# A change to a kernel

A Trainium2 kernel in raw Bass. Each change is traced through the code before it is run; then its result is given, and at the end why.

## The inputs

From the reference program:

~~~python
kernel_name = 'mk_xattn_ffn_d1_seqx_r8_2118c0'
~~~

The reference program's inputs, by name, type and shape:

~~~text
x: float32 [32, 64, 256]
ctx_512: float32 [32, 64, 64]
L0_ffn_router_w: float32 [64, 256]
L0_ffn_gate_up_proj: float32 [64, 128, 256]
L0_ffn_down_proj: float32 [64, 256, 64]
L0_ffn_shared_gate_w: float32 [64, 256]
L0_ffn_shared_up_w: float32 [64, 256]
L0_ffn_shared_down_w: float32 [256, 64]
L0_ffn_shared_expert_gate_w: float32 [1, 256]
~~~

## The kernel

This version passes the check below. Parts that the changes do not touch are left out, as marked.

~~~python
from contextlib import ExitStack
import concourse.bass as bass
from concourse import mybir
F32 = mybir.dt.float32
F32R = mybir.dt.float32r
BF16 = mybir.dt.bfloat16
I32 = mybir.dt.int32
U32 = mybir.dt.uint32
ALU = mybir.AluOpType
ACT = mybir.ActivationFunctionType
AX = mybir.AxisListType.X
P = 128
# ... lines 13 to 15 left out
T = B * S // P
# ... lines 17 to 50 left out
def live(s, lag, rounds):
    return not isinstance(s, int) or 0 <= s - lag < rounds
# ... lines 53 to 86 left out
            before=sb("before", [P, P], BF16),
# ... lines 88 to 103 left out
    before, ones, iota_e, list_base, dest = k["before"], k["ones"], k["iota_e"], k["list_base"], k["dest"]
# ... lines 105 to 249 left out
def route(nc, k, lists, ctx_):
    acc, w_fs, w_sd, mean, rstd, ident = k["acc"], k["w_fs"], k["w_sd"], k["mean"], k["rstd"], k["ident"]
    kvmask, pick, before, ones = k["kvmask"], k["pick"], k["before"], k["ones"]
    iota_e, list_base, dest, weights, chosen = k["iota_e"], k["list_base"], k["dest"], k["weights"], k["chosen"]
    esum = k["esum"]
    with ExitStack() as ctx:
# ... lines 256 to 261 left out
        UR, KV_DMAS = 4, 3
# ... lines 263 to 350 left out
        pe_l = Steps(sem("pe_l"), "logits")
        act_l = Steps(sem("act_l"), "logits")
# ... lines 353 to 360 left out
        pe_sh = Steps(sem("pe_sh"), "shared")
        dve_sh = Steps(sem("dve_sh"), "shared")
# ... lines 363 to 387 left out
        def _(act):
# ... lines 389 to 391 left out
            def load(s, u):
                if later(s, 1):
                    act.wait_ge(*pe_q.past(s - 1, "t"))
                x_t = acc[:, at(s), :].rearrange("p o (v g d) -> p g (o v) d", g=G, d=D)
                for c in range(2):
                    ins = nc.scalar.activation(q_tok[:, :, c, :].rearrange("p g (v d) -> p g v d", d=D), x_t,
                                               ACT.Identity, bias=shift[:, at(s)], scale=rstd[:, at(s)])
                ins.then_inc(*act_load.up("tokens"))
            def key_copy(s, u):
                act.wait_ge(*pe_key.past(s, "t"))
                if later(s, 2):
                    act.wait_ge(*dve_keys.past(s - 2, "spread"))
                nc.scalar.copy(key_t[u % 2][:, :], ps_key).then_inc(*act_key.up("copy"))
            def q_high(s, u):
                act.wait_ge(*pe_q.past(s, "t"))
                if later(s, 2):
                    act.wait_ge(*pe_t.past(s - 2, "t1"))
                    act.wait_ge(*pe_s.past(s - 2, "s3"))
                nc.scalar.copy(q_hi[u % 2][:, :, :, :], ps_qb).then_inc(*act_q.up("high"))
            def values(s, u):
                act.wait_ge(kv_loaded[u], (s - u) * (KV_DMAS * 16 // UR) + KV_DMAS * 16)
                if later(s, 2):
                    act.wait_ge(*pe_v.past(s - 2, "v1"))
                for c in range(2):
                    rows = slice(c * KS, (c + 1) * KS)
                    src = val_in[u][rows, :, :].rearrange("p b (v c d) -> p b v c d", c=2, d=D)[:, :, :, c, :]
                    ins = nc.scalar.copy(vals[u % 2][rows, :, c:KV:2, 0:D], src)
                ins.then_inc(*act_v.up("vals"))
            def exps(s, b):
                act.wait_ge(*pe_t.past(s, f"t{b}"))
                if later(s, 1):
                    act.wait_ge(*pe_v.past(s - 1, f"v{b}"))
                for h in range(2):
                    nc.scalar.activation(probs[b][:, 2 * h:2 * h + 2, :], ps_t[:, 2 * h:2 * h + 2, :],
                                         ACT.Exp, scale=SCALE).then_inc(*act_t.up(f"t{b}{'ab'[h]}"))
            def exps0(s, u):
                exps(s, 0)
            def exps1(s, u):
                exps(s, 1)
            def norm(s, u):
                act.wait_ge(*dve_mv.past(s, "mean"))
                nc.scalar.activation(ln_v[:, :], mv[:, 1:2], ACT.Ln, bias=eps[:, 0:1]).then_inc(*act_n.up("ln"))
                act.wait_ge(*act_n.past(s, "ln"))
                if later(s, 1):
                    act.wait_ge(*dve_n.past(s - 1, "shift"))
                nc.scalar.activation(rs2[:, :], ln_v[:, :], ACT.Exp, scale=-0.5).then_inc(*act_n.up("rstd"))
            def norm_row(s, u):
                act.wait_ge(*dve_n.past(s, "shift"))
                if later(s, UR):
                    act.wait_ge(scattered[u], (s - u) * (16 * TOPK // UR))
                nc.scalar.activation(row[u][:, 0:C], acc[:, at(s), :].rearrange("p o c -> p (o c)"),
                                     ACT.Identity, bias=shift2[:, 0:1], scale=rs_new[:, 0:1]
                                     ).then_inc(*act_row.up("row"))
            def h_copy(s, u):
                act.wait_ge(*pe_h.past(s, "h_t"))
                if later(s, 1):
                    act.wait_ge(*pe_l.past(s - 1, "logits"))
                nc.scalar.copy(h_t[:, :, :], ps_ht).then_inc(*act_h.up("h_t"))
            def logits(s, u):
                act.wait_ge(*pe_l.past(s, "logits"))
                if later(s, 1):
                    act.wait_ge(*dve_g.past(s - 1, "hid"))
                    act.wait_ge(*dve_lmax.past(s - 1, "nlmax"))
                nc.scalar.copy(lg[:, :], ps_lg).then_inc(*act_l.up("logits"))
            def gates(s, u):
                act.wait_ge(*act_l.past(s, "logits"))
                nc.scalar.activation(eg[:, 0:I], lg[:, E:E + I], ACT.Exp, scale=-1.0).then_inc(*act_g.up("e_gates"))
                nc.scalar.activation(eg[:, I:I + 1], lg[:, FS - 1:FS], ACT.Exp, scale=-1.0
                                     ).then_inc(*act_g.up("e_weight"))
                act.wait_ge(*act_g.past(s, "e_weight"))
                nc.scalar.activation(den[:, :], eg[:, :], ACT.Ln, bias=1.0).then_inc(*act_g.up("ln"))
                act.wait_ge(*act_g.past(s, "ln"))
                if later(s, 2):
                    act.wait_ge(*dve_sh.past(s - 2, "shared"))
                nc.scalar.activation(sig[u % 2][:, :], den[:, :], ACT.Exp, scale=-1.0).then_inc(*act_g.up("sig"))
            def choices(s, u):
                act.wait_ge(*dve_lmax.past(s, "nlmax"))
                if later(s, 1):
                    act.wait_ge(*dve_r.past(s - 1, "index"))
                nc.scalar.activation(ex[:, :], lg[:, 0:E], ACT.Exp, bias=nlmax[:, 0:1],
                                     accum_out=esum[:, at(s)]).then_inc(*act_e.up("exp"))
            def hid_copy(s, u):
                act.wait_ge(*pe_hid.past(s, "hid"))
                if later(s, 1):
                    act.wait_ge(*pe_sh.past(s - 1, "shared"))
                nc.scalar.copy(hid_t[:, :], ps_hid).then_inc(*act_hid.up("hid"))
            def step(s, u):
                if live(s, 1, T):
# ... lines 480 to 494 stand in the diff
                if live(s, 4, T):
                    norm(s - 4, (u - 4) % UR)
                    norm_row(s - 4, (u - 4) % UR)
                if live(s, 0, T):
                    load(s, u)
                if live(s, 1, T):
                    values(s - 1, (u - 1) % UR)
            pipelined(act, step, T, LAG, UR, 8)
        @block.tensor
        def _(pe):
            def key_t_(s, u):
                if later(s, 5):
                    pe.wait_ge(*act_hid.past(s - 5, "hid"))
                elif later(s, 1):
                    pe.wait_ge(*act_key.past(s - 1, "copy"))
                pe.wait_ge(*dve_load.past(s, "low"))
                pe.transpose(ps_key, key_hl[:, :, :].bitcast(F32), ident[:, :]).then_inc(*pe_key.up("t"))
            def q_t(s, u):
                if later(s, 1):
                    pe.wait_ge(*dve_q.past(s - 1, "low"))
                pe.wait_ge(*act_load.past(s, "tokens"))
                for g in range(G):
                    mm = pe.transpose(ps_q[:, g, :], q_tok[:, g, :, :], ident[:, :])
                mm.then_inc(*pe_q.up("t"))
            def scores(s, u, i):
                if i == 0:
                    pe.wait_ge(*dve_q.past(s, "low"))
                    pe.wait_ge(*dve_keys.past(s, "spread"))
                b, g2 = i // 2, i % 2
                if i >= 2:
                    pe.wait_ge(*dve_s.past(s, f"s{i - 2}"))
                elif later(s, 1):
                    pe.wait_ge(*dve_s.past(s - 1, f"s{i + 2}"))
                for part, q in ((0, q_hi[u % 2]), (1, q_lo[u % 2])):
                    mm = pe.matmul(ps_s[i % 2][:, :, :], q[:, b, 2 * g2:2 * g2 + 2, :],
                                   keys[u % 2][:, b, :, :], start=part == 0, stop=part == 1)
                mm.then_inc(*pe_s.up(f"s{i}"))
            def scores0(s, u):
                scores(s, u, 0)
            def scores1(s, u):
                scores(s, u, 1)
            def scores2(s, u):
                scores(s, u, 2)
            def scores3(s, u):
                scores(s, u, 3)
            def maxima_t(s, u):
                pe.wait_ge(*dve_s.past(s, "copy"))
                if later(s, 1):
                    pe.wait_ge(*dve_v.past(s - 1, "attn"))
                hold(pe, passed)
                pe.transpose(ps_max, negmax[:, :, :, :], ident[:, :]).then_inc(*pe_m.up("max"))
            def attend(s, u, b):
                if b == 0:
                    pe.wait_ge(*dve_m.past(s, "low"))
                if b == 1:
                    pe.wait_ge(*act_t.past(s, "t0b"))
                elif later(s, 1):
                    pe.wait_ge(*act_t.past(s - 1, "t1b"))
                for j in range(4):
                    kj = keys[u % 2][:, b, 2 * j:2 * j + 2, :]
                    o = ps_t[:, j, :]
                    pe.matmul(o, kj, q_hi[u % 2][:, b, :, :], start=True, stop=False)
                    pe.matmul(o, kj, q_lo[u % 2][:, b, :, :], start=False, stop=False)
                    for g2 in range(2):
                        c = (2 * b + g2) * KV + 2 * j
                        mm = pe.matmul(o[:, g2 * P:(g2 + 1) * P], pick[:, c:c + 2, :], negmax_t[:, :],
                                       start=False, stop=g2 == 1)
                mm.then_inc(*pe_t.up(f"t{b}"))
            def attend0(s, u):
                attend(s, u, 0)
            def attend1(s, u):
                attend(s, u, 1)
            def weigh(s, u, b):
                if b == 0:
                    pe.wait_ge(*act_v.past(s, "vals"))
                    pe.wait_ge(*dve_m.past(s, "low"))
                pe.wait_ge(*act_t.past(s, f"t{b}b"))
                for g2 in range(2):
                    for j in range(4):
                        mm = pe.matmul(ps_pv[:, 2 * b + g2, 2 * j:2 * j + 2, :],
                                       probs[b][:, j, g2 * P:(g2 + 1) * P], vals[u % 2][:, b, 2 * j:2 * j + 2, :],
                                       start=True, stop=True)
                mm.then_inc(*pe_v.up(f"v{b}"))
            def weigh0(s, u):
                weigh(s, u, 0)
            def weigh1(s, u):
                weigh(s, u, 1)
            def h_t_(s, u):
                pe.wait_ge(*act_row.past(s, "row"))
                if later(s, 1):
                    pe.wait_ge(*act_hid.past(s - 1, "hid"))
                if live(s, -4, T):
                    pe.wait_ge(*act_key.past(s + 4, "copy"))
                for c in range(CH):
                    mm = pe.transpose(ps_ht[:, c, :], row[u][:, c * P:(c + 1) * P], ident[:, :])
                mm.then_inc(*pe_h.up("h_t"))
            def logits(s, u):
                pe.wait_ge(*act_h.past(s, "h_t"))
                if later(s, 1):
                    pe.wait_ge(*dve_p.past(s - 1, "slot"))
                    pe.wait_ge(*dve_sh.past(s - 1, "shared"))
                for c in range(CH):
                    mm = pe.matmul(ps_lg, h_t[:, c, :], w_fs[:, c, :], start=c == 0, stop=c == CH - 1)
                mm.then_inc(*pe_l.up("logits"))
            def hidden_t(s, u):
                pe.wait_ge(*dve_g.past(s, "hid"))
                hold(pe, passed)
                pe.transpose(ps_hid, hid[:, :], ident[:, :]).then_inc(*pe_hid.up("hid"))
            def ranks(s, u):
                pe.wait_ge(*dve_r.past(s, "picked"))
                pe.wait_ge(*act_l.past(s, "logits"))
                pe.matmul(ps_rank, before[:, :], picked[u % 2][:, :], start=True, stop=False)
                pe.matmul(ps_rank, ones[:, :], chosen[:, u % 2, :], start=False, stop=True).then_inc(*pe_r.up("rank"))
            def shared(s, u):
                pe.wait_ge(*act_hid.past(s, "hid"))
                pe.matmul(ps_sh, hid_t[:, :], w_sd[:, :], start=True, stop=True).then_inc(*pe_sh.up("shared"))
# ... lines 611 to 639 stand in the diff
                    shared(s - 5, (u - 5) % UR)
            pipelined(pe, step, T, LAG, UR, 8)
        @block.vector
        def _(dve):
            dve.memset(eps[:, :], EPS).then_inc(shift_made, 1)
            nc.vector.scalar_tensor_tensor(out=shift[:, :], in0=mean[:, :, 0], scalar=-1.0, in1=rstd[:, :],
                                           op0=ALU.mult, op1=ALU.mult).then_inc(shift_made, 1)
            def load(s, u):
                dve.wait_ge(kv_loaded[u], (s - u) * (KV_DMAS * 16 // UR) + KV_DMAS * 16)
                if later(s, 1):
                    dve.wait_ge(*pe_key.past(s - 1, "t"))
                dve.tensor_copy(key_hl[:, 0, :], key_in[u][:, :]).then_inc(*dve_load.up("high"))
                dve.wait_ge(*dve_load.past(s, "high"))
                dve.tensor_tensor(key_hl[:, 1, :], key_in[u][:, :], key_hl[:, 0, :].bitcast(F32),
                                  ALU.subtract).then_inc(*dve_load.up("low"))
            def q_low(s, u):
                if later(s, 2):
                    dve.wait_ge(*pe_t.past(s - 2, "t1"))
                    dve.wait_ge(*pe_s.past(s - 2, "s3"))
                dve.wait_ge(*act_q.past(s, "high"))
                dve.tensor_tensor(q_lo[u % 2][:, :, :, :], ps_qb, q_hi[u % 2][:, :, :, :].bitcast(F32),
                                  ALU.subtract).then_inc(*dve_q.up("low"))
            def spread(s, u):
                if later(s, 2):
                    dve.wait_ge(*pe_t.past(s - 2, "t1"))
                    dve.wait_ge(*pe_s.past(s - 2, "s3"))
                dve.wait_ge(*act_key.past(s, "copy"))
                src = key_t[u % 2][:, :].rearrange("p (b o t) -> p b o t", b=2, o=1).broadcast_to([P, 2, KV, KS])
                msk = kvmask[:, :].rearrange("p (a v o) -> p a v o", a=1, o=1).broadcast_to([P, 2, KV, KS])
                dve.tensor_tensor(keys[u % 2][:, :, :, :], src, msk, ALU.mult).then_inc(*dve_keys.up("spread"))
            def maximum(s, i):
                dve.wait_ge(*pe_s.past(s, f"s{i}"))
                if i == 0 and later(s, 1):
                    dve.wait_ge(*pe_m.past(s - 1, "max"))
                dve.tensor_reduce(negmax[:, 0, i, :], ps_s[i % 2][:, :, :], AX, ALU.max, negate=True
                                  ).then_inc(*dve_s.up(f"s{i}"))
            def maximum0(s, u):
                maximum(s, 0)
            def maximum1(s, u):
                maximum(s, 1)
            def maximum2(s, u):
                maximum(s, 2)
            def maximum3(s, u):
                maximum(s, 3)
            def maxima_copy(s, u):
                dve.wait_ge(*dve_s.past(s, "s3"))
                dve.tensor_copy(negmax[:, 1, :, :], negmax[:, 0, :, :]).then_inc(*dve_s.up("copy"))
            def maxima_split(s, u):
                dve.wait_ge(*pe_m.past(s, "max"))
                if later(s, 1):
                    dve.wait_ge(*pe_t.past(s - 1, "t1"))
                dve.tensor_copy(negmax_t[:, :], ps_max).then_inc(*dve_m.up("high"))
                dve.wait_ge(*dve_m.past(s, "high"))
                dve.tensor_tensor(negmax_t[32:64, :], ps_max[32:64, :], negmax_t[32:64, :].bitcast(F32),
                                  ALU.subtract).then_inc(*dve_m.up("low"))
            def divide(s, u):
                dve.wait_ge(*pe_v.past(s, "v1"))
                dve.reciprocal(rden[:, :, :], ps_pv[:, :, :, D]).then_inc(*dve_v.up("recip"))
                dve.wait_ge(*dve_v.past(s, "recip"))
                for b in range(2):
                    for g in range(2):
                        rows = slice(g * S, (g + 1) * S)
                        o = attn[b * S:(b + 1) * S, :].rearrange("p (v h g d) -> p h v g d", h=2, g=2, d=D)
                        r = rden[rows, 2 * b:2 * b + 2, :].rearrange("p h (v o) -> p h v o", o=1)
                        ins = dve.tensor_tensor(o[:, :, :, g, :], ps_pv[rows, 2 * b:2 * b + 2, :, 0:D],
                                                r.broadcast_to([S, 2, KV, D]), ALU.mult)
                ins.then_inc(*dve_v.up("attn"))
            def residual(s, u):
                x_t = acc[:, at(s), :].rearrange("p o c -> p (o c)")
                dve.wait_ge(*act_load.past(s, "tokens"))
                dve.wait_ge(*dve_v.past(s, "attn"))
                dve.tensor_tensor(x_t, x_t, attn[:, :], ALU.add).then_inc(*dve_x.up("sum"))
            def statistics(s, u):
                dve.wait_ge(*dve_x.past(s, "sum"))
                hold(dve, passed)
                dve.bn_stats(st[:, :], acc[:, at(s), :].rearrange("p o c -> p (o c)")).then_inc(*dve_st.up("stats"))
            def variance(s, u):
                dve.wait_ge(*dve_st.past(s, "stats"))
                if later(s, 1):
                    dve.wait_ge(*dve_n.past(s - 1, "shift"))
                hold(dve, passed)
                dve.bn_aggr(mv[:, :], st[:, :]).then_inc(*dve_mv.up("mean"))
            def norm(s, u):
                dve.wait_ge(*act_n.past(s, "rstd"))
                if later(s, 1):
                    dve.wait_ge(*act_row.past(s - 1, "row"))
                na, nb = newton[:, 0:1], newton[:, 1:2]
                dve.scalar_tensor_tensor(out=na, in0=mv[:, 1:2], scalar=EPS, in1=rs2[:, :],
                                         op0=ALU.add, op1=ALU.mult).then_inc(*dve_n.up("a"))
                dve.wait_ge(*dve_n.past(s, "a"))
                dve.scalar_tensor_tensor(out=nb, in0=na, scalar=-0.5, in1=rs2[:, :],
                                         op0=ALU.mult, op1=ALU.mult).then_inc(*dve_n.up("b"))
                dve.wait_ge(*dve_n.past(s, "b"))
                dve.scalar_tensor_tensor(out=rs_new[:, :], in0=nb, scalar=1.5, in1=rs2[:, :],
                                         op0=ALU.add, op1=ALU.mult).then_inc(*dve_n.up("rstd"))
                dve.wait_ge(*dve_n.past(s, "rstd"))
                dve.scalar_tensor_tensor(out=shift2[:, :], in0=mv[:, 0:1], scalar=-1.0, in1=rs_new[:, :],
                                         op0=ALU.mult, op1=ALU.mult).then_inc(*dve_n.up("shift"))
            def logit_max(s, u):
                dve.wait_ge(*act_l.past(s, "logits"))
                if later(s, 1):
                    dve.wait_ge(*act_e.past(s - 1, "exp"))
                dve.tensor_reduce(nlmax[:, :], lg[:, 0:E], AX, ALU.max, negate=True).then_inc(*dve_lmax.up("nlmax"))
            def hidden(s, u):
                dve.wait_ge(*act_g.past(s, "sig"))
                dve.tensor_tensor(silu[:, :], lg[:, E:E + I], sig[u % 2][:, 0:I], ALU.mult
                                  ).then_inc(*dve_g.up("silu"))
                dve.wait_ge(*dve_g.past(s, "silu"))
                if later(s, 1):
                    dve.wait_ge(*pe_hid.past(s - 1, "hid"))
                dve.tensor_tensor(hid[:, :], silu[:, :], lg[:, E + I:E + 2 * I], ALU.mult).then_inc(*dve_g.up("hid"))
            def choose(s, u):
                dve.wait_ge(*act_e.past(s, "exp"))
                hold(dve, passed)
                dve.max(top_e[:, :], ex[:, :]).then_inc(*dve_r.up("top_e"))
                dve.wait_ge(*dve_r.past(s, "top_e"))
                hold(dve, passed)
                dve.match_replace(marked[:, :], top_e[:, :], ex[:, :], -1.0).then_inc(*dve_r.up("marked"))
                dve.max_index(idx[:, :], top_e[:, :], ex[:, :]).then_inc(*dve_r.up("index"))
                dve.wait_ge(*dve_r.past(s, "marked"))
                if later(s, 2):
                    dve.wait_ge(*pe_r.past(s - 2, "rank"))
                dve.tensor_scalar(picked[u % 2][:, :], marked[:, :], 0.0, None, ALU.is_lt).then_inc(*dve_r.up("picked"))
                dve.tensor_copy(weights[:, at(s), :].rearrange("p o k -> p (o k)"), top_e[:, :]
                                ).then_inc(*dve_r.up("weights"))
                dve.wait_ge(*dve_r.past(s, "index"))
                dve.tensor_copy(row[u][:, C:C + TOPK], idx[:, :]).then_inc(*dve_r.up("idx"))
                dve.tensor_copy(row[u][:, C + TOPK:ROW], dest[:, at(s), :].rearrange("p o k -> p (o k)")
                                ).then_inc(*dve_r.up("dest"))
                dve.wait_ge(*dve_r.past(s, "picked"))
                if later(s, 1):
                    dve.wait_ge(*pe_r.past(s - 1, "rank"))
                dve.tensor_tensor(chosen[:, 1 - u % 2, :], chosen[:, u % 2, :], picked[u % 2][:, :], ALU.add
                                  ).then_inc(*dve_r.up("chosen"))
            def places(s, u):
                dve.wait_ge(*pe_r.past(s, "rank"))
                dve.wait_ge(*pe_sh.past(s, "shared"))
                dve.tensor_tensor(slot[:, :], ps_rank, list_base[:, :], ALU.add).then_inc(*dve_p.up("slot"))
                dve.wait_ge(*dve_p.past(s, "slot"))
                dve.tensor_tensor(placed[:, :], slot[:, :], picked[u % 2][:, :], ALU.mult).then_inc(*dve_p.up("placed"))
                dve.wait_ge(*dve_p.past(s, "placed"))
                hold(dve, passed)
                dve.max(posf[:, :], placed[:, :]).then_inc(*dve_p.up("posf"))
                dve.wait_ge(*dve_p.past(s, "posf"))
                if later(s, UR):
                    dve.wait_ge(scattered[u], (s - u) * (16 * TOPK // UR))
                dve.tensor_copy(pos[u][:, :], posf[:, :]).then_inc(*dve_p.up("pos"))
            def shared(s, u):
                dve.wait_ge(*pe_sh.past(s, "shared"))
                dve.wait_ge(*pe_r.past(s, "rank"))
                x_t = acc[:, at(s), :].rearrange("p o c -> p (o c)")
# ... lines 791 to 808 stand in the diff
                    logit_max(s - 5, (u - 5) % UR)
                if live(s, 2, T):
# ... lines 811 to 833 stand in the diff
            for u in range(2):
                pool.memset(vals[u][:, :, :, :], 0.0).then_inc(zeroed, 1)
            pool.wait_ge(zeroed, 2)
            for u in range(2):
                for c in range(2):
                    ins = pool.memset(vals[u][c * KS:(c + 1) * KS, :, c:KV:2, D:D + 1], 1.0)
            ins.then_inc(zeroed, 1)
            def step(s, u):
                pool.wait_ge(*dve_p.past(s, "pos"))
                hold(pool, passed)
                for j in range(TOPK):
                    pool.indirect_dma_start(
                        out=lists, out_offset=bass.IndirectOffsetOnAxis(ap=pos[u][:, j:j + 1], axis=0),
                        in_=row[u][:, :], in_offset=None).then_inc(scattered[u], 16)
            pipelined(pool, step, T, 0, UR, UR)
            for u in range(UR):
                pool.wait_ge(scattered[u], T // UR * TOPK * 16)
def experts(nc, k, lists, results):
    w_gu, w_dn, ident, ones, chosen = k["w_gu"], k["w_dn"], k["ident"], k["ones"], k["chosen"]
    with ExitStack() as ctx:
        def sb(name, shape, dt=F32):
            return ctx.enter_context(nc.sbuf_tensor(f"experts_{name}", shape, dt))
        def sem(name):
            return ctx.enter_context(nc.semaphore(f"experts_{name}"))
        def psum(name, shape):
            return ctx.enter_context(nc.psum_tensor(f"experts_{name}", shape, F32))
        U = 8
        LAG = 4
        rows = [sb(f"rows{u}", [P, ROW]) for u in range(U)]
        rows_t = [sb(f"rows_t{u}", [P, CH, P]) for u in range(2)]
        silu = [sb(f"silu{u}", [P, I]) for u in range(2)]
        hid = [sb(f"hid{u}", [P, I]) for u in range(2)]
        hid_t = [sb(f"hid_t{u}", [I, P]) for u in range(2)]
        made = [sb(f"made{u}", [P, C]) for u in range(U)]
        junk = sb("junk", [P, U, TOPK])
        goes_f = sb("goes_f", [P, U])
        goes = [sb(f"goes{u}", [P, 1], I32) for u in range(U)]
        ps_t = [psum(f"ps_t{u}", [P, CH, P]) for u in range(2)]
        ps_gu = [psum(f"ps_gu{u}", [P, 2 * I]) for u in range(2)]
        ps_h = [psum(f"ps_h{u}", [I, P]) for u in range(2)]
        ps_o = [psum(f"ps_o{u}", [P, C]) for u in range(2)]
        tile_row = sb("tile_row", [1, TILES], I32)
        tile_exp = sb("tile_exp", [1, TILES + 2 * U], I32)
        tile_exp_f = sb("tile_exp_f", [P, TILES])
        steps16 = sb("steps16", [E, T])
        upto = sb("upto", [E, E], BF16)
        iota_j = sb("iota_j", [E, TILES])
        iota_j128 = sb("iota_j128", [1, TILES])
        list_start = sb("list_start", [E, 1])
        exp_id = sb("exp_id", [E, P])
        onesf = sb("onesf", [E, P])
        cnt = sb("cnt", [E, 1])
        fits = sb("fits", [E, T])
        tiles = sb("tiles", [E, 1])
        tiles_b = sb("tiles_b", [E, 1], BF16)
        ends = sb("ends", [E, 1])
        begins = sb("begins", [E, 1])
        ended = sb("ended", [E, TILES])
        own = sb("own", [E, TILES])
        where = sb("where", [E, 1])
        where2 = sb("where2", [E, 1])
        where_r = sb("where_r", [E, P])
        trow = sb("trow", [1, TILES])
        passed = sem("passed")
        const = sem("const")
        const_chain = sem("const_chain")
        pe_tab = Steps(sem("pe_tab"), "count", "ends", "row", "expert")
        dve_tab = Steps(sem("dve_tab"), "count", "fits", "tiles", "tiles_b", "ends", "begins", "ended", "own",
                        "where", "where2", "where_r", "exp_f", "exp", "trow", "row", "recip", "probs", "total",
                        "recip2", "weights")
        loaded = [sem(f"loaded{u}") for u in range(U)]
        stored = [sem(f"stored{u}") for u in range(U)]
        pe_t = Steps(sem("pe_t"), "t")
        act_t = Steps(sem("act_t"), "t")
        pe_gu = Steps(sem("pe_gu"), "gu")
        act_s = Steps(sem("act_s"), "silu")
        dve_h = Steps(sem("dve_h"), "hid")
        pe_h = Steps(sem("pe_h"), "h")
        dve_t = Steps(sem("dve_t"), "h")
        pe_o = Steps(sem("pe_o"), "o")
# ... lines 914 to 942 left out
        def _(sp):
# ... lines 944 to 953 left out
            def begin(s):
                sp.load(row_regs, tile_row[0:1, bass.ds(s, U)])
            pipelined(sp, step, TILES, 0, U, U, begin)
        @block.tensor
        def _(pe):
# ... lines 959 to 966 left out
            def begin(s):
                pe.load(exp_regs, tile_exp[0:1, bass.ds(s, LAG + U - 1)])
# ... lines 969 to 1148 left out
~~~

## The check

Each version is built for the chip and then run in the instruction-level simulator with its race detector on. The run must end, and the outputs must be finite and agree with the reference within bounds. A version can fail by a data race, a semaphore race, a deadlock, NaN or inf, wrong values, a read of memory that it has not written, or a refusal by the build. The simulator fills memory that was never written with NaN and refuses most reads of bytes that still belong to an earlier tile. The race detector takes semaphore waits and drains, with what follows from them, as order. Queue order serves between TensorE's matmuls and transposes, except in the row-tile case below; on another engine it does not order a compute instruction's write after an earlier compute instruction's read, whatever the distance. It also counts as data races, when nothing orders them, two engines on one PSUM bank and 32-partition quadrant, reads included; two matmuls from different row tiles of one tiling mode into one bank and quadrant; and two Pool instructions in which different Q7 cores both read or both write the same 16 partitions, the cores being counted from each operand's start partition. A wait on an engine's compute instruction covers its earlier compute instructions. Most reads of SBUF or PSUM bytes last written under another tensor's name are refused, padding included.

## Change 1, to the kernel above

~~~diff
--- before.py
+++ after.py
@@ -480,15 +480,15 @@
                     key_copy(s - 1, (u - 1) % UR)
                 if live(s, 5, T):
                     h_copy(s - 5, (u - 5) % UR)
+                if live(s, 3, T):
+                    exps0(s - 3, (u - 3) % UR)
+                if live(s, 5, T):
                     logits(s - 5, (u - 5) % UR)
                     gates(s - 5, (u - 5) % UR)
                 if live(s, 3, T):
-                    exps0(s - 3, (u - 3) % UR)
+                    exps1(s - 3, (u - 3) % UR)
                 if live(s, 5, T):
                     choices(s - 5, (u - 5) % UR)
-                if live(s, 3, T):
-                    exps1(s - 3, (u - 3) % UR)
-                if live(s, 5, T):
                     hid_copy(s - 5, (u - 5) % UR)
                 if live(s, 1, T):
                     q_high(s - 1, (u - 1) % UR)
@@ -611,29 +611,31 @@
             def step(s, u):
                 if live(s, 1, T):
                     key_t_(s - 1, (u - 1) % UR)
+                if live(s, 3, T):
+                    maxima_t(s - 3, (u - 3) % UR)
+                if live(s, 1, T):
                     q_t(s - 1, (u - 1) % UR)
                 if live(s, 2, T):
                     scores0(s - 2, (u - 2) % UR)
-                if live(s, 3, T):
-                    maxima_t(s - 3, (u - 3) % UR)
                 if live(s, 5, T):
                     h_t_(s - 5, (u - 5) % UR)
+                if live(s, 3, T):
+                    attend0(s - 3, (u - 3) % UR)
                 if live(s, 2, T):
                     scores1(s - 2, (u - 2) % UR)
                 if live(s, 5, T):
                     logits(s - 5, (u - 5) % UR)
                 if live(s, 3, T):
-                    attend0(s - 3, (u - 3) % UR)
+                    attend1(s - 3, (u - 3) % UR)
                 if live(s, 2, T):
                     scores2(s - 2, (u - 2) % UR)
                 if live(s, 3, T):
-                    attend1(s - 3, (u - 3) % UR)
+                    weigh0(s - 3, (u - 3) % UR)
                 if live(s, 2, T):
                     scores3(s - 2, (u - 2) % UR)
                 if live(s, 5, T):
                     hidden_t(s - 5, (u - 5) % UR)
                 if live(s, 3, T):
-                    weigh0(s - 3, (u - 3) % UR)
                     weigh1(s - 3, (u - 3) % UR)
                 if live(s, 5, T):
                     ranks(s - 5, (u - 5) % UR)
@@ -791,18 +793,21 @@
                 dve.scalar_tensor_tensor(out=x_t, in0=ps_sh, scalar=sig[u % 2][:, I:I + 1], in1=x_t,
                                          op0=ALU.mult, op1=ALU.add).then_inc(*dve_sh.up("shared"))
             def step(s, u):
-                if live(s, 6, T):
-                    shared(s - 6, (u - 6) % UR)
                 if live(s, 4, T):
                     divide(s - 4, (u - 4) % UR)
                 if live(s, 3, T):
                     maxima_split(s - 3, (u - 3) % UR)
+                if live(s, 6, T):
+                    shared(s - 6, (u - 6) % UR)
+                    places(s - 6, (u - 6) % UR)
                 if live(s, 2, T):
                     maximum0(s - 2, (u - 2) % UR)
                 if live(s, 4, T):
                     residual(s - 4, (u - 4) % UR)
                 if live(s, 2, T):
                     maximum1(s - 2, (u - 2) % UR)
+                if live(s, 0, T):
+                    load(s, u)
                 if live(s, 4, T):
                     statistics(s - 4, (u - 4) % UR)
                 if live(s, 5, T):
@@ -811,23 +816,19 @@
                     maximum2(s - 2, (u - 2) % UR)
                 if live(s, 4, T):
                     variance(s - 4, (u - 4) % UR)
+                if live(s, 1, T):
+                    q_low(s - 1, (u - 1) % UR)
                 if live(s, 5, T):
                     hidden(s - 5, (u - 5) % UR)
                 if live(s, 2, T):
                     maximum3(s - 2, (u - 2) % UR)
+                    maxima_copy(s - 2, (u - 2) % UR)
                 if live(s, 5, T):
                     choose(s - 5, (u - 5) % UR)
-                if live(s, 2, T):
-                    maxima_copy(s - 2, (u - 2) % UR)
                 if live(s, 1, T):
-                    q_low(s - 1, (u - 1) % UR)
                     spread(s - 1, (u - 1) % UR)
                 if live(s, 4, T):
                     norm(s - 4, (u - 4) % UR)
-                if live(s, 5, T):
-                    places(s - 5, (u - 5) % UR)
-                if live(s, 0, T):
-                    load(s, u)
             pipelined(dve, step, T, LAG, UR, 8)
         @block.gpsimd
         def _(pool):
~~~

### Trace

1. The hunks, in order.
 - ACT `step`: `exps0(s-3)` goes ahead of `logits`/`gates(s-5)`, and `exps1(s-3)` ahead of `choices(s-5)`. `hid_copy(s-5)` and then `q_high(s-1)` stay last of this group. Touches ps_t, probs, act_t.
 - PE `step`: `maxima_t(s-3)` goes to second place. `attend0`, `attend1` and `weigh0` each move up. Touches ps_max, ps_t, ps_pv.
 - DVE `step`, first part: `shared(s-6)` follows `maxima_split`. `places` becomes lag 6 and follows it. `load(s)` follows `maximum1`. Touches ps_sh, ps_rank, slot, placed, posf, pos, key_hl.
 - DVE `step`, second part: `q_low(s-1)` goes before `hidden(s-5)`, `maxima_copy(s-2)` before `choose(s-5)`, and the old calls of `places` and `load` go.

2. Does ACT's new order block at `exps0`? Take step 5, u = 1. `exps0(2)` waits `pe_t.past(s, "t0")`, from `attend0(2)`. That needs `dve_m` "low" of 2, and `maxima_split(2)` is near the front of DVE's step. `divide(1)` before it needs "v1" of item 1, issued in PE's step 4. Between them on PE, `h_t_(0)` needs `act_key` of item 4 and `act_row` of item 0; `key_copy(4)` comes before `exps0` and `norm_row(0)` ran in step 4. No block.

3. Is ps_max written too early by the moved `maxima_t`? It waits for `dve_s` "copy" of s-3, from DVE's step s-1, and `dve_v` "attn" of s-4, from the head of DVE's step s. `weigh0` keeps its waits on "low", "vals" and "t0b". The previous divide is finished before either matmul writes ps_pv. Closed by those waits.

4. `places` at lag 6: is picked overwritten? At step 8, `places(2)` reads picked[0], while `choose(3)` writes picked[1]. `choose(4)` at step 9 rewrites picked[0]; by then DVE has passed its own wait on "placed" of 2. For posf, `places(3)` waits for rank 3, which waits for "picked" of 3, issued after "pos" of 2. PE `logits(3)` in step 8 waits for "slot" and "shared" of item 2, both now early in DVE's step 8. `norm_row(4)` in step 8 needs the scatter of item 0, whose pos belongs to DVE's step 6. All ordered.

5. `load(s)` earlier: it waits for `pe_key` "t" of s-1, which is the first PE call of step s and needs `dve_load` "low" of s-1, from DVE's previous step. The wait is satisfiable and also orders the overwrite of key_hl.

6. `q_low(s-1)` before `hidden(s-5)`: who supplies its input, and when? It has `dve.wait_ge(*act_q.past(s, "high"))`. The increment is in ACT's `q_high(s-1)`, called after `hid_copy(s-5)` in ACT's step.
 - Steps 1 to 4: `live(s, 5, T)` is false, as s-5 is negative, so `hid_copy` and `hidden` are absent. `q_high` needs only `pe_q` "t" and older releases. `q_low(0)` to `q_low(3)` proceed.
 - Step 5: DVE reaches `q_low(4)` and waits for `act_q` "high" of 4. ACT must first run `hid_copy(0)`, with `act.wait_ge(*pe_hid.past(s, "hid"))`. PE's `hidden_t(0)` supplies that after `pe.wait_ge(*dve_g.past(s, "hid"))`. DVE's `hidden(0)` makes that increment, and now stands after `q_low(4)`.

7. Could an earlier increment meet one of these waits? `past(s, ...)` names this item's own step in all three: item 4 for act_q, item 0 for pe_hid and dve_g. Item 0 has no earlier "hid" increment. Each of `q_high`, `hid_copy`, `hidden_t` and `hidden` has one call per step in the listed step bodies. Engines run separate streams, but each sequencer must pass its waits in its own order, so nothing inside one stream skips ahead.

8. The cycle is DVE `q_low(4)` → ACT `q_high(4)` → ACT `hid_copy(0)` → PE `hidden_t(0)` → DVE `hidden(0)` → behind DVE `q_low(4)`. In a middle step such as 9 it would be items 8 and 4. Before the change `hidden(0)` preceded `q_low(4)`, so the edge that closes the loop is new. `maxima_copy(s-2)` ahead of `choose(s-5)` waits only for DVE's own "s3", so it adds no second cycle.

9. Weighing: the reordered PSUM and SBUF accesses checked keep ordering waits, and no race precedes step 5. The cycle does not depend on timing and is met on every schedule at the first step where items s-1 and s-5 are both live. The forecast is a hang of DVE, ACT and PE at step 5.

Verdict before the run: it deadlocks (chance of passing: 2 in 100).

### Result

The version deadlocked.

~~~text
DeadlockException: Deadlock detected!
simulate(): machine quiescent with 11 timeline(s) still parked — deadlock:
  Core 0: ACT waits for PE, PE waits for DVE, DVE waits for ACT.
  The program has branches, so an instruction said to be still to come may never run.
  Core 0: ACT is stuck at I-1014 (TensorCopy, kernel.py:477): route_pe_hid (Sem163) is 0 and must be >= 1. PE I-1991 (Matmult, kernel.py:602) would add 1, but comes 1 instruction after I-1990, where PE is stuck; 11 more instructions would add to it.
  Core 0: PE is stuck at I-1990 (EventSemaphore, just before kernel.py:602): route_dve_g (Sem161) is 0 and must be >= 2. DVE I-3241 (TensorTensor, kernel.py:747) would add 1, but comes 1 instruction after I-3239, where DVE is stuck; 23 more instructions would add to it.
  Core 0: DVE is stuck at I-3239 (TensorTensor, kernel.py:662): route_act_q (Sem136) is 4 and must be >= 5. ACT I-1018 (TensorCopy, kernel.py:410) would add 1, but comes 2 instructions after I-1014, where ACT is stuck; 7 more instructions 
~~~

## Trying a fix

Step 8 found this cycle. ACT at line 477 is `hid_copy(0)`, `route_pe_hid` 0 of 1; PE waits before line 602 with `route_dve_g` 0 of 2; DVE at line 662 is `q_low(4)`, `route_act_q` 4 of 5. The message is cut after ACT's increment.

~~~diff
--- before.py
+++ after.py
@@ -490,7 +490,8 @@
                 if live(s, 5, T):
                     choices(s - 5, (u - 5) % UR)
-                    hid_copy(s - 5, (u - 5) % UR)
                 if live(s, 1, T):
                     q_high(s - 1, (u - 1) % UR)
+                if live(s, 5, T):
+                    hid_copy(s - 5, (u - 5) % UR)
                 if live(s, 4, T):
                     norm(s - 4, (u - 4) % UR)
~~~

`q_high(4)` now needs only `q_t(4)`, `attend1(2)` and older scores, none of which waits for `hidden(0)`. So `q_low(4)` completes, and `hidden(0)`, `hidden_t(0)` and `hid_copy(0)` follow. The early `q_low` stays. The risk is that "high" no longer covers the same step's `hid_copy`; `key_t_`, `h_t_` and `shared` keep their own "hid" waits. A race hidden by the deadlock or resting on left-out lines remains possible, but none was found. Chance of passing: 88 in 100.

The patched version passed the check.

The run confirms that the swap on ACT ends the deadlock with no error showing behind it; the patched version was not run on a chip. It cures the fault and keeps DVE's early `q_low`. The forecast's "needs only" is too narrow: `q_high(4)` also stands behind `choices(0)`, whose "nlmax" comes from `logit_max(0)`, ahead of `q_low(4)`. Given up is `hid_copy` ahead of `q_high`, an order that change 1 had kept. `q_low` after `hidden` would also do, untested.

## Why change 1 failed

The deciding rule comes from the code and the message: waits in one engine's stream are passed in order, so streams waiting in a ring never move. Before the change, `hidden` stood ahead of `q_low` on DVE, so `hid_copy` could finish before `q_high` was needed. A chip would hang too, since the Trainium skill's page on debugging hangs names an unsatisfiable set of semaphore waits as a usual cause.

The trace in hindsight. Steps 6 to 8 decided it, and they hold. The result settles that steps 1 to 4 of the loop get through and that its step 5 reaches these three waits, so the moved `maxima_t` and `attend0` do not block earlier. The lag of 6 for `places` and the earlier `load`, cleared in steps 4 and 5 of the trace, remain in the patched version, which passed. The trace named no second fault, and the run showed none.

To carry over. When calls are reordered inside the pipelined step of even one engine, take each call moved ahead of another, follow its wait to the producer's stream, and check whether that producer, or anything ahead of it in its stream, depends through any chain of waits on the call that was overtaken, starting at the first step where both lags are live.
